# A change to a kernel

A Trainium2 kernel in Tile for eight cores. Each change is traced through the code before it is run; then its result is given, and at the end why.

## The inputs

From the reference program:

~~~python
kernel_name = 'mk_adj_preln_d2_adj_r2_941539'
~~~

The reference program's inputs, by name, type and shape, before any split over the cores:

~~~text
x: bfloat16 [5120, 64]
adj: bfloat16 [5120, 5120]
L0_gnn_W_u: bfloat16 [64, 64]
L0_gnn_diag_u: bfloat16 [2048]
L0_gnn_par_u: bfloat16 [2]
L0_gnn_W_i: bfloat16 [64, 64]
L0_gnn_diag_i: bfloat16 [3072]
L0_gnn_par_i: bfloat16 [2]
L0_gnn_ln_gamma: bfloat16 [64]
L0_gnn_ln_beta: bfloat16 [64]
L1_gnn_W1: bfloat16 [64, 64]
L1_gnn_wih1: bfloat16 [192, 64]
L1_gnn_whh1: bfloat16 [192, 64]
L1_gnn_bih1: bfloat16 [192]
L1_gnn_bhh1: bfloat16 [192]
L1_gnn_W2: bfloat16 [64, 64]
L1_gnn_wih2: bfloat16 [192, 64]
L1_gnn_whh2: bfloat16 [192, 64]
L1_gnn_bih2: bfloat16 [192]
L1_gnn_bhh2: bfloat16 [192]
~~~

## The kernel

This version passes the check below.

~~~python
import concourse.bass as bass
from concourse import mybir
from concourse.masks import make_identity
BF = mybir.dt.bfloat16
F32 = mybir.dt.float32
ACT = mybir.ActivationFunctionType
ALU = mybir.AluOpType
ENG = mybir.EngineType
G8 = [list(range(8))]
EPS = 1e-5
IN_FLIGHT = 3
BLKS = ((0, 1), (2, 3, 4))
NB = (2, 3)
CB = ((0, 128), (128, 320))
POS = {0: 0, 3: 128, 2: 256, 4: 384, 1: 512}
MOV = {(0, 0): (0, 128), (1, 0): (128, 320), (1, 1): (320, 512), (0, 1): (512, 640)}
PIECES = (
    ((0, 0, 128, 0, 0), (1, 0, 128, 1, 0)),
    ((3, 0, 128, 0, 128), (4, 0, 128, 1, 192), (2, 0, 64, 0, 256), (2, 64, 64, 1, 128)),
)
def input_shard_spec():
    c = ("core_a", "core_b", "hbm")
    return {"x": (c, None), "adj": (c, None)}
def bcast_rows(ap, n=128):
    return bass.AP(tensor=ap.tensor, offset=ap.offset, ap=[[0, n]] + list(ap.ap))
def flat(ap):
    return ap.rearrange("p b f -> p (b f)")
def kernel(tc, ins, outs):
    nc = tc.nc
    with tc.sbuf_pool(name="big", bufs=1) as big, tc.sbuf_pool(name="wk", bufs=1) as wk, tc.psum_pool(
        name="ps", bufs=1
    ) as psum:
        buf = {
            nm: [big.tile([128, 8, 64 * NB[c]], BF, name=f"{nm}{c}") for c in range(2)]
            for nm in ("rv", "tall", "h2all", "h1all", "oall")
        }
        with tc.manual_schedule(
            engines={ENG.PE, ENG.DVE, ENG.Activation, ENG.Pool, ENG.SP}
        ), tc.collective(
            replica_groups=G8, shared_outs=[t[:] for ts in buf.values() for t in ts], sems=10
        ) as cc:
            body(tc, nc, ins, outs[0], big, wk, psum, buf, cc)
def body(tc, nc, ins, out, big, wk, psum, buf, cc):
    x, adj = ins["x"], ins["adj"]
    sem = iter(cc.sems)
    def bank(tag, shape, dt=F32, name="pt"):
        return psum.tile(shape, dt, name=name, tag=tag)
    def exchange(dst, src, **kw):
        k = next(sem)
        n = cc.remote_dma_broadcast_einops(dst[:], src, remote_sem=k, **kw)
        cc.wait_inc(k, n, acquire=[dst[:]])
    def mm(o, a, b, start, stop=True):
        nc.tensor.matmul(o, lhsT=a, rhs=b, start=start, stop=stop, skip_group_check=True)
    AG = dict(repeat="R p f -> S p R f")
    def small(dst, src):
        nc.sync.dma_start(out=dst, in_=src)
    zz = wk.tile([128, 512], BF, name="zz")
    nc.vector.memset(zz[:], 0.0)
    epsc = wk.tile([128, 1], F32, name="epsc")
    nc.vector.memset(epsc[:], EPS)
    warm = wk.tile([128, 1], F32, name="warm")
    nc.scalar.activation(warm[:], epsc[:], ACT.Sqrt)
    xo = wk.tile([128, 5, 64], BF, name="xo")
    small(xo[:], x[:, :].rearrange("(b p) f -> p b f", p=128))
    dg = wk.tile([40, 128], BF, name="dg")
    W0 = wk.tile([128, 64], BF, name="W0")
    par = wk.tile([128, 4], BF, name="par")
    gb = wk.tile([128, 2, 64], BF, name="gb")
    brow = wk.tile([12, 2, 64], BF, name="brow")
    wl = [
        (wk.tile([64, 64], BF, name=f"W{l}"), wk.tile([64, 6, 2, 64], BF, name=f"wcat{l}")) for l in range(2)
    ]
    def dup(ap, outer):
        return bass.AP(tensor=ap.tensor, offset=ap.offset, ap=outer + [[0, 2], [1, 64]])
    def gru_small(l):
        jobs = [lambda: small(wl[l][0][:], ins[f"L1_gnn_W{l + 1}"][:, :])]
        for i, nm in enumerate(("wih", "whh")):
            for h in range(2):
                jobs.append(
                    lambda i=i, nm=nm, h=h: small(
                        wl[l][1][:, 3 * i : 3 * i + 3, h, :],
                        ins[f"L1_gnn_{nm}{l + 1}"][:, :].rearrange("(g o) d -> o g d", g=3),
                    )
                )
        for i, nm in enumerate(("bih", "bhh")):
            r = 6 * l + 3 * i
            jobs.append(
                lambda r=r, nm=nm: small(
                    brow[r : r + 3, :, :], dup(ins[f"L1_gnn_{nm}{l + 1}"][:], [[64, 3]])
                )
            )
        return jobs
    after = {
        0: [
            lambda: small(dg[0:16, :], ins["L0_gnn_diag_u"][:].rearrange("(g p) -> g p", p=128)),
            lambda: small(dg[16:40, :], ins["L0_gnn_diag_i"][:].rearrange("(g p) -> g p", p=128)),
            lambda: small(par[:, 0:2], bcast_rows(ins["L0_gnn_par_u"][:])),
            lambda: small(par[:, 2:4], bcast_rows(ins["L0_gnn_par_i"][:])),
        ],
        1: [
            lambda: small(W0[0:64, :], ins["L0_gnn_W_u"][:, :]),
            lambda: small(W0[64:128, :], ins["L0_gnn_W_i"][:, :]),
        ],
        4: [
            lambda: small(gb[:, 0, :], bcast_rows(ins["L0_gnn_ln_gamma"][:])),
            lambda: small(gb[:, 1, :], bcast_rows(ins["L0_gnn_ln_beta"][:])),
        ],
    }
    jobs = gru_small(0) + gru_small(1)
    for i in range(7):
        after[5 + i] = jobs[2 * i : 2 * i + 2]
    L = [[None] * 8 for _ in range(2)]
    adj_dmas = []
    for c in (1, 0):
        w, c0 = 128 * NB[c], 128 * BLKS[c][0]
        for S in range(8):
            t = big.tile([128, 5, w], BF, name=f"L{c}{S}")
            d = nc.sync.dma_start(
                out=t[:], in_=adj[:, 640 * S + c0 : 640 * S + c0 + w].rearrange("(b p) j -> p b j", p=128)
            )
            if len(adj_dmas) >= IN_FLIGHT:
                tc.add_manual_dep(
                    d.ins,
                    adj_dmas[-IN_FLIGHT].ins.name,
                    mybir.DependencyInfo(mybir.DependencyClass.Sync, mybir.DependencyReason.DATA),
                    reason="bound the loads in flight, so that exchanges get through",
                )
            for j in after.get(len(adj_dmas), ()):
                j()
            adj_dmas.append(d)
            L[c][S] = t
    ident = wk.tile([128, 128], BF, name="ident")
    make_identity(nc, ident[:])
    bd = [[wk.tile([128, 3, 128], BF, name=f"bd{l}{i}") for i in range(2)] for l in range(2)]
    for l in range(2):
        for i in range(2):
            nc.gpsimd.memset(bd[l][i][:], 0.0)
    D = wk.tile([128, 40], F32, name="D")
    mk = wk.tile([128, 40], F32, name="mk")
    for hf in range(2):
        sl = slice(64 * hf, 64 * hf + 64)
        nc.vector.memset(mk[sl, 0:16], 1.0 - hf)
        nc.vector.memset(mk[sl, 16:40], 1.0 * hf)
    pid = nc.vector.partition_id()
    def spin(o, n, start=True):
        for _ in range(n):
            nc.tensor.matmul(o, lhsT=zz[:, 0:128], rhs=zz[:, 0 : o.shape[-1]], start=start, stop=True, skip_group_check=True)
    dum0 = bank("p0", [128, 512], name="dum")
    spin(dum0[:], 8)
    def ln_stats(src, nm, n):
        st = wk.tile([128, n, 6], F32, name=f"st{nm}")
        mv = wk.tile([128, n, 2], F32, name=f"mv{nm}")
        rstd = wk.tile([128, n], F32, name=f"rstd{nm}")
        for b in range(n):
            nc.vector.bn_stats(out=st[:, b, :], in_=src[:, b, :])
        for b in range(n):
            nc.vector.bn_aggr(out=mv[:, b, :], in_=st[:, b, :])
        nc.scalar.activation(rstd[:], mv[:, :, 1], ACT.Sqrt, bias=epsc[:])
        return mv, rstd, wk.tile([128, n, 64], F32, name=f"xc{nm}")
    def ln_relu(src, nm, n, out, between=None):
        mv, rstd, u = ln_stats(src, nm, n)
        nc.vector.tensor_tensor(u[:], src[:], mv[:, :, 0:1].to_broadcast([128, n, 64]), ALU.subtract)
        if between:
            between()
        nc.vector.reciprocal(rstd[:], rstd[:])
        nc.vector.scalar_tensor_tensor(
            out, u[:], 0.0, rstd[:].unsqueeze(2).to_broadcast([128, n, 64]), ALU.max, ALU.mult
        )
        return rstd
    P = [big.tile([128, 8, 64 * NB[c]], BF, name=f"P{c}") for c in range(2)]
    AT = [[None] * 5 for _ in range(8)]
    cnt = [0, 0]
    def transposes(c, S, act):
        for i, b in enumerate(BLKS[c]):
            at = big.tile([128, 640], BF, name=f"AT{S}_{b}")
            pT = bank(f"T{cnt[0] % 3}", [128, 640], BF, name="pT")
            cnt[0] += 1
            for k in range(5):
                nc.tensor.transpose(
                    pT[:, POS[k] : POS[k] + 128], in_=L[c][S][:, k, 128 * i : 128 * i + 128], identity=ident[:]
                )
            if act[i]:
                nc.scalar.copy(at[:], pT[:])
            else:
                nc.vector.tensor_copy(at[:], pT[:])
            AT[S][b] = at
    def pass1(c, Ss):
        n = NB[c]
        tp = bank(f"t{cnt[1] % 2}", [128, len(Ss), n, 64], name="tp")
        cnt[1] += 1
        for s, S in enumerate(Ss):
            for i in range(n):
                for k in range(5):
                    mm(
                        tp[:, s, i, :],
                        L[c][S][:, k, 128 * i : 128 * i + 128],
                        e[:, k, :],
                        start=(s == 0 and i == 0 and k == 0),
                        stop=(k == 4),
                    )
        nc.vector.tensor_copy(P[c][:, Ss[0] : Ss[0] + len(Ss), :], tp[:].rearrange("p s b f -> p s (b f)"))
    def a2a(c):
        exchange(buf["rv"][c], P[c][:], rearrange="R p S f -> S p R f")
    def t_gather(c, tm):
        exchange(buf["tall"][c], tm[:], **AG)
    def tsum(c):
        ts = bank("p0", [128, 64 * NB[c]], name="tsum")
        for R in range(8):
            mm(ts[:], ident[:], buf["rv"][c][:, R, :], start=(R == 0), stop=(R == 7))
        tm = wk.tile([128, 64 * NB[c]], BF, name=f"tm{c}")
        nc.vector.tensor_copy(tm[:], ts[:])
        t_gather(c, tm)
    def tsum_pool(c):
        w, rv = 64 * NB[c], buf["rv"][c]
        a = wk.tile([128, 4, w], F32, name="tsa")
        tm = wk.tile([128, w], BF, name=f"tm{c}")
        nc.gpsimd.tensor_tensor(a[:], rv[:, 0:4, :], rv[:, 4:8, :], ALU.add)
        nc.gpsimd.tensor_tensor(a[:, 0:2, :], a[:, 0:2, :], a[:, 2:4, :], ALU.add)
        nc.gpsimd.tensor_tensor(tm[:], a[:, 0, :], a[:, 1, :], ALU.add)
        t_gather(c, tm)
    dgp = bank("hA", [128, 40], BF, name="dgp")
    nc.tensor.transpose(dgp[:], in_=dg[:], identity=ident[0:40, 0:40])
    pp = wk.tile([128, 2], F32, name="pp")
    sd = wk.tile([128, 5], F32, name="sd")
    mo = wk.tile([128, 5], F32, name="mo")
    hd = wk.tile([128, 5, 2, 64], BF, name="hd")
    h = hd[:, :, 0, :]
    ln_relu(xo, "x", 5, h, lambda: nc.vector.tensor_copy(mo[:], mk[:, bass.ds(pid * 5, 5)]))
    nc.vector.tensor_copy(hd[:, :, 1, :], h)
    parv = par[:].rearrange("p (a b) -> p a b", b=2)
    nc.vector.tensor_tensor(pp[:], parv[:, :, 0], parv[:, :, 1], ALU.mult)
    transposes(1, 0, (1, 1, 1))
    hTp0 = bank("hB", [128, 5, 128], BF, name="hTp0")
    for b in range(5):
        nc.tensor.transpose(hTp0[:, b, :], in_=hd[:, b].rearrange("p v f -> p (v f)"), identity=ident[:])
    hT0 = wk.tile([128, 5, 128], BF, name="hT0")
    nc.vector.tensor_tensor(hT0[:], hTp0[:], mo[:].unsqueeze(2).to_broadcast([128, 5, 128]), ALU.mult)
    nc.vector.tensor_scalar(D[:, 0:16], dgp[:, 0:16], pp[:, 0:1], None, ALU.mult)
    nc.vector.tensor_scalar(D[:, 16:40], dgp[:, 16:40], pp[:, 1:2], None, ALU.mult)
    nc.vector.tensor_copy(sd[:], D[:, bass.ds(pid * 5, 5)])
    transposes(1, 1, (1, 1, 1))
    ep = bank("hA", [128, 5, 64], name="ep")
    for b in range(5):
        mm(ep[:, b, :], hT0[:, b, :], W0[:], start=(b == 0))
    e = wk.tile([128, 5, 64], BF, name="e")
    for b in range(5):
        nc.vector.scalar_tensor_tensor(e[:, b, :], ep[:, b, :], sd[:, b : b + 1], h[:, b, :], ALU.mult, ALU.add)
    base = wk.tile([128, 5, 64], F32, name="base")
    nc.gpsimd.tensor_tensor(base[:], xo[:], h, ALU.add)
    nc.gpsimd.tensor_tensor(base[:], base[:], gb[:, 1:2, :].to_broadcast([128, 5, 64]), ALU.add)
    gru = []
    bst = wk.tile([128, 12], F32, name="bst")
    def prep1(l):
        W, wcat = wl[l]
        wTp = bank("p0", [128, 8, 64], BF, name="wTp")
        for g in range(6):
            nc.tensor.transpose(
                wTp[:, g, :], in_=wcat[:, g].rearrange("p a b -> p (a b)"), identity=ident[0:64, 0:64]
            )
        nc.tensor.transpose(wTp[0:64, 6, :], in_=W[:], identity=ident[0:64, 0:64])
        WT = wk.tile([64, 2, 64], BF, name=f"WT{l}")
        nc.scalar.copy(WT[:], wTp[0:64, 6:7, :].to_broadcast([64, 2, 64]))
        wiT = wk.tile([64, 192], BF, name=f"wiT{l}")
        nc.scalar.copy(wiT[:], wTp[0:64, 0:3, :].rearrange("p g o -> p (g o)"))
        for hf in range(2):
            sl = slice(64 * hf, 64 * hf + 64)
            nc.scalar.copy(bd[l][1][sl, :, sl], wTp[sl, 3:6, :])
        return WT, wiT
    def prep2(l, WT, wiT):
        bdi, bdh = bd[l]
        Wcp = bank("T2", [128, 3, 64], name="Wcp")
        mm(Wcp[:].rearrange("p g o -> p (g o)"), WT[:].rearrange("p a b -> p (a b)"), wiT[:], start=True)
        for hf in range(2):
            sl = slice(64 * hf, 64 * hf + 64)
            nc.scalar.copy(bdi[sl, :, sl], Wcp[sl, :, :])
    def prep_bias():
        bp = bank("p0", [128, 12], BF, name="bp")
        nc.tensor.transpose(bp[:], in_=brow[:].rearrange("p a b -> p (a b)"), identity=ident[0:12, 0:12])
        nc.scalar.copy(bst[:], bp[:])
        for l in range(2):
            bs = wk.tile([128, 5], F32, name=f"bs{l}")
            o = 6 * l
            nc.gpsimd.tensor_tensor(bs[:, 0:1], bst[:, o : o + 1], bst[:, o + 3 : o + 4], ALU.add)
            nc.gpsimd.tensor_tensor(bs[:, 2:3], bst[:, o + 1 : o + 2], bst[:, o + 4 : o + 5], ALU.add)
            nc.gpsimd.tensor_scalar(bs[:, 1:2], bs[:, 2:3], -1.0, None, ALU.mult)
            nc.gpsimd.tensor_copy(bs[:, 3:4], bst[:, o + 2 : o + 3])
            nc.gpsimd.tensor_copy(bs[:, 4:5], bst[:, o + 5 : o + 6])
            gru.append((bd[l][0], bd[l][1], bs))
    transposes(1, 2, (1, 0, 1))
    pass1(1, (0, 1))
    transposes(1, 3, (0, 1, 0))
    pass1(1, (2, 3))
    transposes(1, 4, (1, 0, 1))
    pass1(1, (4, 5))
    transposes(1, 5, (0, 1, 0))
    pass1(1, (6,))
    pass1(1, (7,))
    a2a(1)
    transposes(1, 6, (1, 0, 1))
    transposes(1, 7, (0, 1, 0))
    transposes(0, 0, (1, 0))
    pass1(0, (0, 1))
    tsum_pool(1)
    transposes(0, 1, (1, 0))
    transposes(0, 2, (1, 0))
    pass1(0, (2, 3))
    transposes(0, 3, (1, 0))
    prep_bias()
    pass1(0, (4, 5))
    transposes(0, 4, (1, 0))
    pass1(0, (6,))
    pass1(0, (7,))
    a2a(0)
    for S in (5, 6, 7):
        transposes(0, S, (1, 0))
    tall = buf["tall"]
    hh = [bank(f"h{'AB'[c]}", [128, NB[c], 64], name=f"hh{c}") for c in range(2)]
    def pass2(cin, co, first, last):
        for ko, k in enumerate(BLKS[co]):
            for S in range(8):
                for i, b in enumerate(BLKS[cin]):
                    mm(
                        hh[co][:, ko, :],
                        AT[S][b][:, POS[k] : POS[k] + 128],
                        tall[cin][:, S, 64 * i : 64 * i + 64],
                        start=(first and S == 0 and i == 0 and ko == 0),
                        stop=(last and S == 7 and b == BLKS[cin][-1]),
                    )
    tsum(0)
    pass2(1, 0, True, False)
    pass2(0, 0, False, True)
    pass2(1, 1, True, False)
    pass2(0, 1, False, True)
    x1 = [wk.tile([128, NB[c], 64], F32, name=f"x1{c}") for c in range(2)]
    hT = wk.tile([128, 320], BF, name="hT")
    h2 = [wk.tile([128, NB[c], 64], BF, name=f"h2{c}") for c in range(2)]
    for c in range(2):
        n, b0 = NB[c], BLKS[c][0]
        mv, rstd, u = ln_stats(hh[c], f"g{c}", n)
        for b in range(n):
            nc.vector.scalar_tensor_tensor(
                u[:, b, :], hh[c][:, b, :], mv[:, b, 0:1], gb[:, 0, :], ALU.subtract, ALU.mult
            )
        nc.vector.reciprocal(rstd[:], rstd[:])
        for b in range(n):
            nc.vector.scalar_tensor_tensor(
                x1[c][:, b, :], u[:, b, :], rstd[:, b : b + 1], base[:, b0 + b, :], ALU.mult, ALU.add
            )
        if c == 1:
            w0 = prep1(0)
        rs2 = ln_relu(x1[c], f"y{c}", n, h2[c][:])
        exchange(buf["h2all"][c], flat(h2[c][:]), **AG)
    nc.scalar.activation(warm[:], rs2[:, 0:1], ACT.Sigmoid)
    ov = out[:, :].rearrange("(s b p) f -> p s b f", p=128, b=5)
    hall = buf["h2all"]
    W = [CB[c][1] - CB[c][0] for c in range(2)]
    for l in range(2):
        bdi, bdh, bs = gru[l]
        hTn = wk.tile([128, 320], BF, name="hTn") if l == 0 else None
        sp = [bank(("hA", "hB")[c], [128, W[c]], name=f"sp{c}") for c in range(2)]
        def agg(cin, co, S, i, b):
            for hf in range(2):
                m0, m1 = MOV[co, hf]
                mm(
                    sp[co][64 * hf : 64 * hf + 64, :],
                    hall[cin][:, S, 64 * i : 64 * i + 64],
                    AT[S][b][:, m0:m1],
                    start=(cin == 0 and S == 0 and i == 0),
                    stop=(cin == 1 and S == 7 and i == NB[1] - 1),
                )
        for S in range(8):
            for i, b in enumerate(BLKS[0]):
                for co in range(2):
                    agg(0, co, S, i, b)
        if l == 0:
            hTp = bank("T2", [128, 320], name="hTp")
            for c in range(2):
                for b, p0, w, hf, c0 in PIECES[c]:
                    mm(
                        hTp[64 * hf : 64 * hf + 64, c0 : c0 + w],
                        h2[c][:, b - BLKS[c][0], :],
                        ident[:, p0 : p0 + w],
                        start=(c == 0),
                    )
            nc.vector.tensor_copy(hT[:], hTp[:])
        if l == 0:
            prep2(0, *w0)
            w1 = prep1(1)
        rz = [bank(("T0", "T1")[c], [128, 2, W[c]], name=f"rz{c}") for c in range(2)]
        nn = [bank(("t0", "t1")[c], [128, 2, W[c]], name=f"nn{c}") for c in range(2)]
        def gh(c):
            cs = slice(*CB[c])
            for g, (d, i) in enumerate(((rz, 0), (rz, 1), (nn, 0))):
                mm(d[c][:, i, :], bdh[:, g, :], hT[:, cs], start=(i == 0), stop=False)
        def gi(c, copy):
            sT = wk.tile([128, W[c]], BF, name=f"sT{l}{c}")
            copy(sT[:], sp[c][:])
            for g, (d, i) in enumerate(((rz, 0), (rz, 1), (nn, 1))):
                mm(d[c][:, i, :], bdi[:, g, :], sT[:], start=False)
        def gates(c):
            cs, w, v = slice(*CB[c]), W[c], f"{l}{c}"
            r = wk.tile([128, w], BF, name="r" + v)
            nc.scalar.activation(r[:], rz[c][:, 0, :], ACT.Sigmoid, bias=bs[:, 0:1])
            q = wk.tile([128, w], F32, name="q" + v)
            nc.vector.scalar_tensor_tensor(q[:], nn[c][:, 0, :], bs[:, 4:5], r[:], ALU.add, ALU.mult)
            nc.vector.tensor_tensor(q[:], q[:], nn[c][:, 1, :], ALU.add)
            z = wk.tile([128, w], BF, name="z" + v)
            nc.scalar.activation(z[:], rz[c][:, 1, :], ACT.Sigmoid, bias=bs[:, 2:3])
            omz = wk.tile([128, w], BF, name="omz" + v)
            nc.scalar.activation(omz[:], rz[c][:, 1, :], ACT.Sigmoid, bias=bs[:, 1:2], scale=-1.0)
            nt = wk.tile([128, w], BF, name="n" + v)
            nc.scalar.activation(nt[:], q[:], ACT.Tanh, bias=bs[:, 3:4])
            zh = wk.tile([128, w], BF, name="zh" + v)
            nc.vector.tensor_tensor(zh[:], z[:], hT[:, cs], ALU.mult)
            no = wk.tile([128, w], BF, name="no" + v)
            nc.vector.tensor_tensor(no[:], nt[:], omz[:], ALU.mult)
            return zh, no
        def to_rows(c, nat, src, k):
            for pi, (b, p0, pw, hf, c0) in enumerate(PIECES[c]):
                mm(
                    nat[p0 : p0 + pw, b - BLKS[c][0], :],
                    src[:, c0 - CB[c][0] : c0 - CB[c][0] + pw],
                    ident[:, 64 * hf : 64 * hf + 64],
                    start=(k == 0 and pi == 0),
                    stop=(k == 1),
                )
        def finish(c, nat, zh, no):
            cs, n = slice(*CB[c]), NB[c]
            if l == 0:
                h1 = wk.tile([128, n, 64], BF, name=f"h1{c}")
                nc.vector.tensor_relu(h1[:], nat[:])
                exchange(buf["h1all"][c], flat(h1[:]), **AG)
            else:
                o = wk.tile([128, n, 64], BF, name=f"o{c}")
                nc.vector.scalar_tensor_tensor(o[:], nat[:], 0.0, x1[c][:], ALU.max, ALU.add)
                oall = buf["oall"][c]
                exchange(oall, flat(o[:]), **AG)
                for i, b in enumerate(BLKS[c]):
                    nc.sync.dma_start(out=ov[:, :, b], in_=oall[:, :, 64 * i : 64 * i + 64])
        gh(0)
        gh(1)
        fi, se = (0, 1) if l == 0 else (1, 0)
        jb = [(S, i, b) for S in range(8) for i, b in enumerate(BLKS[1])]
        for t in jb:
            agg(1, fi, *t)
        for t in jb[:8]:
            agg(1, se, *t)
        gi(fi, nc.vector.tensor_copy)
        zh0, no0 = gates(fi)
        nat0 = bank("p0", [128, NB[fi], 64], name="nat")
        for t in jb[8:20]:
            agg(1, se, *t)
        to_rows(fi, nat0, zh0, 0)
        for t in jb[20:]:
            agg(1, se, *t)
        to_rows(fi, nat0, no0, 1)
        finish(fi, nat0, zh0, no0)
        gi(se, nc.scalar.copy)
        zh1, no1 = gates(se)
        if l == 0:
            prep2(1, *w1)
        nat1 = bank("T2", [128, NB[se], 64], name="nat")
        to_rows(se, nat1, zh1, 0)
        to_rows(se, nat1, no1, 1)
        finish(se, nat1, zh1, no1)
        if l == 0:
            for c, zh, no in ((fi, zh0, no0), (se, zh1, no1)):
                cs = slice(*CB[c])
                nc.vector.tensor_tensor(hTn[:, cs], zh[:], no[:], ALU.add)
                nc.vector.tensor_relu(hTn[:, cs], hTn[:, cs])
            hT, hall = hTn, buf["h1all"]
~~~

## The check

Each version is built for the chip and then run in the instruction-level simulator with its race detector on. The run must end, and the outputs must be finite and agree with the reference within bounds. A version can fail by a data race, a semaphore race, a deadlock, NaN or inf, wrong values, a read of memory that it has not written, or a refusal by the build. The simulator fills memory that was never written with NaN and refuses most reads of bytes that still belong to an earlier tile. Tile gives a tile its slot at its first write; tiles of one tag take their slots in the order in which the code first writes them, while other ready work may be reordered; a deadlock over slots is found when the kernel is built.

## Change 1, to the kernel above

~~~diff
--- before.py
+++ after.py
@@ -12,11 +12,11 @@
 BLKS = ((0, 1), (2, 3, 4))
 NB = (2, 3)
 CB = ((0, 128), (128, 320))
-POS = {0: 0, 3: 128, 2: 256, 4: 384, 1: 512}
+POS = {0: 0, 2: 128, 3: 256, 4: 384, 1: 512}
 MOV = {(0, 0): (0, 128), (1, 0): (128, 320), (1, 1): (320, 512), (0, 1): (512, 640)}
 PIECES = (
     ((0, 0, 128, 0, 0), (1, 0, 128, 1, 0)),
-    ((3, 0, 128, 0, 128), (4, 0, 128, 1, 192), (2, 0, 64, 0, 256), (2, 64, 64, 1, 128)),
+    ((2, 0, 128, 0, 128), (4, 0, 128, 1, 192), (3, 0, 64, 0, 256), (3, 64, 64, 1, 128)),
 )
 def input_shard_spec():
     c = ("core_a", "core_b", "hbm")
@@ -52,6 +52,13 @@
     def mm(o, a, b, start, stop=True):
         nc.tensor.matmul(o, lhsT=a, rhs=b, start=start, stop=stop, skip_group_check=True)
     AG = dict(repeat="R p f -> S p R f")
+    def after_ins(i, earlier):
+        tc.add_manual_dep(
+            i.ins,
+            earlier.ins.name,
+            mybir.DependencyInfo(mybir.DependencyClass.Sync, mybir.DependencyReason.DATA),
+            reason="order of the transfers",
+        )
     def small(dst, src):
         nc.sync.dma_start(out=dst, in_=src)
     zz = wk.tile([128, 512], BF, name="zz")
@@ -106,9 +113,7 @@
             lambda: small(gb[:, 1, :], bcast_rows(ins["L0_gnn_ln_beta"][:])),
         ],
     }
-    jobs = gru_small(0) + gru_small(1)
-    for i in range(7):
-        after[5 + i] = jobs[2 * i : 2 * i + 2]
+    after[15] = gru_small(0) + gru_small(1)
     L = [[None] * 8 for _ in range(2)]
     adj_dmas = []
     for c in (1, 0):
@@ -119,12 +124,7 @@
                 out=t[:], in_=adj[:, 640 * S + c0 : 640 * S + c0 + w].rearrange("(b p) j -> p b j", p=128)
             )
             if len(adj_dmas) >= IN_FLIGHT:
-                tc.add_manual_dep(
-                    d.ins,
-                    adj_dmas[-IN_FLIGHT].ins.name,
-                    mybir.DependencyInfo(mybir.DependencyClass.Sync, mybir.DependencyReason.DATA),
-                    reason="bound the loads in flight, so that exchanges get through",
-                )
+                after_ins(d, adj_dmas[-IN_FLIGHT])
             for j in after.get(len(adj_dmas), ()):
                 j()
             adj_dmas.append(d)
@@ -216,7 +216,8 @@
         tm = wk.tile([128, w], BF, name=f"tm{c}")
         nc.gpsimd.tensor_tensor(a[:], rv[:, 0:4, :], rv[:, 4:8, :], ALU.add)
         nc.gpsimd.tensor_tensor(a[:, 0:2, :], a[:, 0:2, :], a[:, 2:4, :], ALU.add)
-        nc.gpsimd.tensor_tensor(tm[:], a[:, 0, :], a[:, 1, :], ALU.add)
+        d = nc.gpsimd.tensor_tensor(tm[:], a[:, 0, :], a[:, 1, :], ALU.add)
+        after_ins(d, adj_dmas[-2])
         t_gather(c, tm)
     dgp = bank("hA", [128, 40], BF, name="dgp")
     nc.tensor.transpose(dgp[:], in_=dg[:], identity=ident[0:40, 0:40])
@@ -274,7 +275,7 @@
             sl = slice(64 * hf, 64 * hf + 64)
             nc.scalar.copy(bdi[sl, :, sl], Wcp[sl, :, :])
     def prep_bias():
-        bp = bank("p0", [128, 12], BF, name="bp")
+        bp = bank("T2", [128, 12], BF, name="bp")
         nc.tensor.transpose(bp[:], in_=brow[:].rearrange("p a b -> p (a b)"), identity=ident[0:12, 0:12])
         nc.scalar.copy(bst[:], bp[:])
         for l in range(2):
@@ -305,25 +306,28 @@
     transposes(0, 2, (1, 0))
     pass1(0, (2, 3))
     transposes(0, 3, (1, 0))
-    prep_bias()
     pass1(0, (4, 5))
     transposes(0, 4, (1, 0))
     pass1(0, (6,))
+    transposes(0, 5, (1, 0))
     pass1(0, (7,))
     a2a(0)
-    for S in (5, 6, 7):
+    for S in (6, 7):
         transposes(0, S, (1, 0))
     tall = buf["tall"]
-    hh = [bank(f"h{'AB'[c]}", [128, NB[c], 64], name=f"hh{c}") for c in range(2)]
+    hA = bank("hA", [128, 2, 64], name="hh")
+    hh = {0: hA[:, 0, :], 1: hA[:, 1, :]}
+    for b, tag in ((2, "t0"), (3, "t1"), (4, "hB")):
+        hh[b] = bank(tag, [128, 64], name="hh")[:]
     def pass2(cin, co, first, last):
-        for ko, k in enumerate(BLKS[co]):
+        for k in BLKS[co]:
             for S in range(8):
                 for i, b in enumerate(BLKS[cin]):
                     mm(
-                        hh[co][:, ko, :],
+                        hh[k],
                         AT[S][b][:, POS[k] : POS[k] + 128],
                         tall[cin][:, S, 64 * i : 64 * i + 64],
-                        start=(first and S == 0 and i == 0 and ko == 0),
+                        start=(first and S == 0 and i == 0 and k != 1),
                         stop=(last and S == 7 and b == BLKS[cin][-1]),
                     )
     tsum(0)
@@ -336,136 +340,211 @@
     h2 = [wk.tile([128, NB[c], 64], BF, name=f"h2{c}") for c in range(2)]
     for c in range(2):
         n, b0 = NB[c], BLKS[c][0]
-        mv, rstd, u = ln_stats(hh[c], f"g{c}", n)
+        st = wk.tile([128, n, 6], F32, name=f"stg{c}")
+        mv = wk.tile([128, n, 2], F32, name=f"mvg{c}")
+        rstd = wk.tile([128, n], F32, name=f"rstdg{c}")
+        u = wk.tile([128, n, 64], F32, name=f"ug{c}")
+        def center(b):
+            nc.vector.scalar_tensor_tensor(
+                u[:, b, :], hh[b0 + b], mv[:, b, 0:1], gb[:, 0, :], ALU.subtract, ALU.mult
+            )
         for b in range(n):
-            nc.vector.scalar_tensor_tensor(
-                u[:, b, :], hh[c][:, b, :], mv[:, b, 0:1], gb[:, 0, :], ALU.subtract, ALU.mult
-            )
+            nc.vector.bn_stats(out=st[:, b, :], in_=hh[b0 + b])
+            nc.vector.bn_aggr(out=mv[:, b, :], in_=st[:, b, :])
+            if b < n - 1:
+                center(b)
+        nc.scalar.activation(rstd[:], mv[:, :, 1], ACT.Sqrt, bias=epsc[:])
+        center(n - 1)
         nc.vector.reciprocal(rstd[:], rstd[:])
         for b in range(n):
             nc.vector.scalar_tensor_tensor(
                 x1[c][:, b, :], u[:, b, :], rstd[:, b : b + 1], base[:, b0 + b, :], ALU.mult, ALU.add
             )
         if c == 1:
+            prep_bias()
             w0 = prep1(0)
         rs2 = ln_relu(x1[c], f"y{c}", n, h2[c][:])
         exchange(buf["h2all"][c], flat(h2[c][:]), **AG)
     nc.scalar.activation(warm[:], rs2[:, 0:1], ACT.Sigmoid)
-    ov = out[:, :].rearrange("(s b p) f -> p s b f", p=128, b=5)
-    hall = buf["h2all"]
     W = [CB[c][1] - CB[c][0] for c in range(2)]
-    for l in range(2):
+    hall = (buf["h2all"], buf["h1all"])
+    hTs = (hT, wk.tile([128, 320], BF, name="hTn"))
+    x1d = [nc.dram_tensor(f"x1d{c}", [128 * NB[c], 64], F32)[:, :] for c in range(2)]
+    x1p = [wk.tile([128, NB[c], 64], F32, name=f"x1p{c}") for c in range(2)]
+    class Layer:
+        pass
+    def layer(l):
+        y = Layer()
         bdi, bdh, bs = gru[l]
-        hTn = wk.tile([128, 320], BF, name="hTn") if l == 0 else None
-        sp = [bank(("hA", "hB")[c], [128, W[c]], name=f"sp{c}") for c in range(2)]
+        y.sp = [bank(("T0", "T1")[c], [128, W[c]], name=f"sp{c}") for c in range(2)]
         def agg(cin, co, S, i, b):
             for hf in range(2):
                 m0, m1 = MOV[co, hf]
                 mm(
-                    sp[co][64 * hf : 64 * hf + 64, :],
-                    hall[cin][:, S, 64 * i : 64 * i + 64],
+                    y.sp[co][64 * hf : 64 * hf + 64, :],
+                    hall[l][cin][:, S, 64 * i : 64 * i + 64],
                     AT[S][b][:, m0:m1],
                     start=(cin == 0 and S == 0 and i == 0),
                     stop=(cin == 1 and S == 7 and i == NB[1] - 1),
                 )
-        for S in range(8):
-            for i, b in enumerate(BLKS[0]):
-                for co in range(2):
-                    agg(0, co, S, i, b)
-        if l == 0:
-            hTp = bank("T2", [128, 320], name="hTp")
-            for c in range(2):
-                for b, p0, w, hf, c0 in PIECES[c]:
-                    mm(
-                        hTp[64 * hf : 64 * hf + 64, c0 : c0 + w],
-                        h2[c][:, b - BLKS[c][0], :],
-                        ident[:, p0 : p0 + w],
-                        start=(c == 0),
-                    )
-            nc.vector.tensor_copy(hT[:], hTp[:])
-        if l == 0:
-            prep2(0, *w0)
-            w1 = prep1(1)
-        rz = [bank(("T0", "T1")[c], [128, 2, W[c]], name=f"rz{c}") for c in range(2)]
-        nn = [bank(("t0", "t1")[c], [128, 2, W[c]], name=f"nn{c}") for c in range(2)]
+        y.agg = agg
+        def psum():
+            y.rz = [bank(("hA", "hB")[c], [128, 2, W[c]], name=f"rz{c}") for c in range(2)]
+            y.nn = [bank(("t0", "t1")[c], [128, 2, W[c]], name=f"nn{c}") for c in range(2)]
         def gh(c):
             cs = slice(*CB[c])
-            for g, (d, i) in enumerate(((rz, 0), (rz, 1), (nn, 0))):
-                mm(d[c][:, i, :], bdh[:, g, :], hT[:, cs], start=(i == 0), stop=False)
+            for g, (d, i) in enumerate(((y.rz, 0), (y.rz, 1), (y.nn, 0))):
+                mm(d[c][:, i, :], bdh[:, g, :], hTs[l][:, cs], start=(i == 0), stop=False)
         def gi(c, copy):
             sT = wk.tile([128, W[c]], BF, name=f"sT{l}{c}")
-            copy(sT[:], sp[c][:])
-            for g, (d, i) in enumerate(((rz, 0), (rz, 1), (nn, 1))):
+            y.last = copy(sT[:], y.sp[c][:])
+            for g, (d, i) in enumerate(((y.rz, 0), (y.rz, 1), (y.nn, 1))):
                 mm(d[c][:, i, :], bdi[:, g, :], sT[:], start=False)
-        def gates(c):
-            cs, w, v = slice(*CB[c]), W[c], f"{l}{c}"
-            r = wk.tile([128, w], BF, name="r" + v)
-            nc.scalar.activation(r[:], rz[c][:, 0, :], ACT.Sigmoid, bias=bs[:, 0:1])
-            q = wk.tile([128, w], F32, name="q" + v)
-            nc.vector.scalar_tensor_tensor(q[:], nn[c][:, 0, :], bs[:, 4:5], r[:], ALU.add, ALU.mult)
-            nc.vector.tensor_tensor(q[:], q[:], nn[c][:, 1, :], ALU.add)
-            z = wk.tile([128, w], BF, name="z" + v)
-            nc.scalar.activation(z[:], rz[c][:, 1, :], ACT.Sigmoid, bias=bs[:, 2:3])
-            omz = wk.tile([128, w], BF, name="omz" + v)
-            nc.scalar.activation(omz[:], rz[c][:, 1, :], ACT.Sigmoid, bias=bs[:, 1:2], scale=-1.0)
-            nt = wk.tile([128, w], BF, name="n" + v)
-            nc.scalar.activation(nt[:], q[:], ACT.Tanh, bias=bs[:, 3:4])
-            zh = wk.tile([128, w], BF, name="zh" + v)
-            nc.vector.tensor_tensor(zh[:], z[:], hT[:, cs], ALU.mult)
-            no = wk.tile([128, w], BF, name="no" + v)
-            nc.vector.tensor_tensor(no[:], nt[:], omz[:], ALU.mult)
-            return zh, no
-        def to_rows(c, nat, src, k):
-            for pi, (b, p0, pw, hf, c0) in enumerate(PIECES[c]):
+        y.psum, y.gh, y.gi = psum, gh, gi
+        T = {}
+        for c in range(2):
+            for nm, dt in (("r", BF), ("q", F32), ("z", BF), ("omz", BF), ("n", BF), ("zh", BF), ("no", BF)):
+                T[nm, c] = wk.tile([128, W[c]], dt, name=f"{nm}{l}{c}")
+        def sig(c):
+            nc.scalar.activation(T["r", c][:], y.rz[c][:, 0, :], ACT.Sigmoid, bias=bs[:, 0:1])
+            nc.scalar.activation(T["z", c][:], y.rz[c][:, 1, :], ACT.Sigmoid, bias=bs[:, 2:3])
+            nc.scalar.activation(T["omz", c][:], y.rz[c][:, 1, :], ACT.Sigmoid, bias=bs[:, 1:2], scale=-1.0)
+        def q(c):
+            t = T["q", c]
+            nc.vector.scalar_tensor_tensor(t[:], y.nn[c][:, 0, :], bs[:, 4:5], T["r", c][:], ALU.add, ALU.mult)
+            nc.vector.tensor_tensor(t[:], t[:], y.nn[c][:, 1, :], ALU.add)
+        def tanh(c):
+            nc.scalar.activation(T["n", c][:], T["q", c][:], ACT.Tanh, bias=bs[:, 3:4])
+        def zh(c):
+            nc.vector.tensor_tensor(T["zh", c][:], T["z", c][:], hTs[l][:, slice(*CB[c])], ALU.mult)
+        def no(c):
+            nc.vector.tensor_tensor(T["no", c][:], T["n", c][:], T["omz", c][:], ALU.mult)
+        y.sig, y.q, y.tanh, y.zh, y.no = sig, q, tanh, zh, no
+        y.T = T
+        def to_rows(c, nat, k):
+            src, c00 = T[("zh", "no")[k], c], CB[c][0]
+            if l == 0:
+                pieces = [
+                    (b - BLKS[c][0], p0, pw, hf, slice(c0 - c00, c0 - c00 + pw)) for b, p0, pw, hf, c0 in PIECES[c]
+                ]
+            else:
+                n = NB[c]
+                pieces = [
+                    (b, 64 * hf, 64, hf, slice(b, b + 63 * n + 1, n)) for b in range(n) for hf in range(2)
+                ]
+            for pi, (b, p0, pw, hf, cs) in enumerate(pieces):
                 mm(
-                    nat[p0 : p0 + pw, b - BLKS[c][0], :],
-                    src[:, c0 - CB[c][0] : c0 - CB[c][0] + pw],
+                    nat[p0 : p0 + pw, b, :],
+                    src[:, cs],
                     ident[:, 64 * hf : 64 * hf + 64],
                     start=(k == 0 and pi == 0),
                     stop=(k == 1),
                 )
-        def finish(c, nat, zh, no):
-            cs, n = slice(*CB[c]), NB[c]
-            if l == 0:
-                h1 = wk.tile([128, n, 64], BF, name=f"h1{c}")
-                nc.vector.tensor_relu(h1[:], nat[:])
-                exchange(buf["h1all"][c], flat(h1[:]), **AG)
-            else:
-                o = wk.tile([128, n, 64], BF, name=f"o{c}")
-                nc.vector.scalar_tensor_tensor(o[:], nat[:], 0.0, x1[c][:], ALU.max, ALU.add)
-                oall = buf["oall"][c]
-                exchange(oall, flat(o[:]), **AG)
-                for i, b in enumerate(BLKS[c]):
-                    nc.sync.dma_start(out=ov[:, :, b], in_=oall[:, :, 64 * i : 64 * i + 64])
-        gh(0)
-        gh(1)
-        fi, se = (0, 1) if l == 0 else (1, 0)
-        jb = [(S, i, b) for S in range(8) for i, b in enumerate(BLKS[1])]
-        for t in jb:
-            agg(1, fi, *t)
-        for t in jb[:8]:
-            agg(1, se, *t)
-        gi(fi, nc.vector.tensor_copy)
-        zh0, no0 = gates(fi)
-        nat0 = bank("p0", [128, NB[fi], 64], name="nat")
-        for t in jb[8:20]:
-            agg(1, se, *t)
-        to_rows(fi, nat0, zh0, 0)
-        for t in jb[20:]:
-            agg(1, se, *t)
-        to_rows(fi, nat0, no0, 1)
-        finish(fi, nat0, zh0, no0)
-        gi(se, nc.scalar.copy)
-        zh1, no1 = gates(se)
-        if l == 0:
-            prep2(1, *w1)
-        nat1 = bank("T2", [128, NB[se], 64], name="nat")
-        to_rows(se, nat1, zh1, 0)
-        to_rows(se, nat1, no1, 1)
-        finish(se, nat1, zh1, no1)
-        if l == 0:
-            for c, zh, no in ((fi, zh0, no0), (se, zh1, no1)):
-                cs = slice(*CB[c])
-                nc.vector.tensor_tensor(hTn[:, cs], zh[:], no[:], ALU.add)
-                nc.vector.tensor_relu(hTn[:, cs], hTn[:, cs])
-            hT, hall = hTn, buf["h1all"]
+        y.to_rows = to_rows
+        return y
+    JA = [(S, i, b) for S in range(8) for i, b in enumerate(BLKS[0])]
+    JB = [(S, i, b) for S in range(8) for i, b in enumerate(BLKS[1])]
+    def a_in(y, lo, hi):
+        for t in JA[lo:hi]:
+            for co in range(2):
+                y.agg(0, co, *t)
+    def b_in(y, co, lo, hi):
+        for t in JB[lo:hi]:
+            y.agg(1, co, *t)
+    def h1_out(c, nat):
+        h1 = wk.tile([128, NB[c], 64], BF, name=f"h1{c}")
+        nc.vector.tensor_relu(h1[:], nat[:])
+        exchange(buf["h1all"][c], flat(h1[:]), **AG)
+    def o_out(c, nat):
+        o = wk.tile([128, NB[c], 64], BF, name=f"o{c}")
+        nc.vector.scalar_tensor_tensor(o[:], nat[:], 0.0, x1p[c][:], ALU.max, ALU.add)
+        oall = buf["oall"][c]
+        exchange(oall, flat(o[:]), **AG)
+        n, b0 = NB[c], BLKS[c][0]
+        ov = out[:, :].rearrange("(s r) f -> s r f", s=8)[:, 128 * b0 : 128 * (b0 + n), :]
+        nc.sync.dma_start(out=ov.rearrange("s (p b) f -> p s (b f)", b=n), in_=oall[:])
+    def nat_bank(c, tag):
+        return bank(tag, [128, NB[c], 64], name="nat")
+    y = layer(0)
+    a_in(y, 0, 8)
+    prep2(0, *w0)
+    a_in(y, 8, 16)
+    hTp = bank("T2", [128, 320], name="hTp")
+    for c in range(2):
+        for b, p0, w, hf, c0 in PIECES[c]:
+            mm(
+                hTp[64 * hf : 64 * hf + 64, c0 : c0 + w],
+                h2[c][:, b - BLKS[c][0], :],
+                ident[:, p0 : p0 + w],
+                start=(c == 0),
+            )
+    nc.vector.tensor_copy(hT[:], hTp[:])
+    w1 = prep1(1)
+    y.psum()
+    y.gh(0)
+    y.gh(1)
+    b_in(y, 0, 0, 24)
+    b_in(y, 1, 0, 4)
+    y.gi(0, nc.vector.tensor_copy)
+    for c in range(2):
+        st = nc.sync.dma_start(out=x1d[c].rearrange("(b p) f -> p b f", p=128), in_=x1[c][:])
+        after_ins(st, y.last)
+        ld = nc.sync.dma_start(out=x1p[c][:], in_=x1d[c].rearrange("(p b) f -> p b f", b=NB[c]))
+        after_ins(ld, st)
+    y.sig(0)
+    y.q(0)
+    y.tanh(0)
+    y.zh(0)
+    y.no(0)
+    nat0 = nat_bank(0, "p0")
+    b_in(y, 1, 4, 18)
+    y.to_rows(0, nat0, 0)
+    b_in(y, 1, 18, 24)
+    y.to_rows(0, nat0, 1)
+    h1_out(0, nat0)
+    y.gi(1, nc.scalar.copy)
+    y.sig(1)
+    y.q(1)
+    y.tanh(1)
+    y.zh(1)
+    y.no(1)
+    prep2(1, *w1)
+    nat1 = nat_bank(1, "T2")
+    y2 = layer(1)
+    a_in(y2, 0, 4)
+    y.to_rows(1, nat1, 0)
+    a_in(y2, 4, 6)
+    y.to_rows(1, nat1, 1)
+    h1_out(1, nat1)
+    for c in range(2):
+        cs = slice(*CB[c])
+        nc.vector.tensor_tensor(hTs[1][:, cs], y.T["zh", c][:], y.T["no", c][:], ALU.add)
+        nc.vector.tensor_relu(hTs[1][:, cs], hTs[1][:, cs])
+    y = y2
+    a_in(y, 6, 16)
+    y.psum()
+    y.gh(0)
+    y.gh(1)
+    b_in(y, 1, 0, 24)
+    b_in(y, 0, 0, 5)
+    y.gi(1, nc.vector.tensor_copy)
+    y.sig(1)
+    y.q(1)
+    y.zh(1)
+    b_in(y, 0, 5, 24)
+    y.gi(0, nc.scalar.copy)
+    y.tanh(1)
+    y.no(1)
+    y.sig(0)
+    nat1 = nat_bank(1, "p0")
+    y.to_rows(1, nat1, 0)
+    y.to_rows(1, nat1, 1)
+    y.q(0)
+    o_out(1, nat1)
+    y.tanh(0)
+    y.zh(0)
+    y.no(0)
+    nat0 = nat_bank(0, "T2")
+    y.to_rows(0, nat0, 0)
+    y.to_rows(0, nat0, 1)
+    o_out(0, nat0)
~~~

### Trace

1. The diff, in order:
 - `POS`/`PIECES`: blocks 2 and 3 swap places in the AT columns and transposed pieces.
 - `after_ins`: wraps the manual dependency; the adjacency loop uses it.
 - `after[15]`: all 14 small GRU loads move behind the last adjacency load.
 - `tsum_pool`: its last add depends on `adj_dmas[-2]`.
 - `prep_bias`: bank p0 becomes T2, and the call moves to just before `prep1(0)`.
 - Transposes of S=5 move before `pass1(0, (7,))`.
 - `hh`: blocks 0 and 1 in hA, block 2 in t0, block 3 in t1, block 4 in hB; start flags follow.
 - LN after pass 2 is split per block (`center`).
 - GRU becomes `layer(l)`: `sp` in T0/T1, `rz` in hA/hB, `nn` in t0/t1, `nat` in p0/T2. Layer 1 work starts inside layer 0's tail.
 - `x1d`/`x1p`: x1 goes through DRAM to a row-interleaved layout.
 - `to_rows`: layer 1 gets strided pieces; `o_out` stores with a `(p b)` layout.

2. Do `POS`, `MOV` and `PIECES` still agree? For co=1, half 0 takes AT columns 128:320, which is block 2 whole and block 3 rows 0-63. `PIECES` has `(2, 0, 128, 0, 128)` and `(3, 0, 64, 0, 256)`, the same order. Half 1 takes 320:512, block 3 rows 64-127 then block 4; the pieces are `(3, 64, 64, 1, 128)` and `(4, 0, 128, 1, 192)`. They agree. Half 0 now holds chunk rows 0..191 and half 1 rows 192..383, in row order.

3. Loads. `adj_dmas` has lengths 0..15 at lookup, so `after[15]` fires once, on the last trip, and all 14 loads are issued. Their first readers are `prep_bias`, now later, and `prep1`. The dependency on `adj_dmas[-2]` points from a Pool add to a load traced earlier, whose own chain goes only to earlier loads. No cycle.

4. Pass 2 flags: `start=(first and S == 0 and i == 0 and k != 1)`. k=0 clears hA over all 128 partitions; k=1 has clear bits at columns 64..127 and overwrites. k=2,3,4 each start in their own bank. `pass2(0, ...)` has first=False and accumulates. This closes. t0 and t1 were last read by the pass-1 copies, which precede.

5. Tag order. T2: transposes, `bp`, `Wcp`, `hTp`, `Wcp`, layer 0 `nat1`, layer 1 `nat0`. p0: `tsum`, two `wTp`, layer 0 `nat0`, layer 1 `nat1`. T0/T1: transposes, `sp`, then layer 1 `sp`, whose first write in `a_in(y2, 0, 4)` follows `y.gi(0, ...)` and `y.gi(1, ...)`, the readers of the old ones. Layer 1's `y.psum()` tiles are first written after `sig(1)` and `q(1)` were issued, and those depend only on earlier work. Eight tags, largest use 1536 B in a 2 KiB bank. No slot cycle is visible.

6. Could `a_in(y2, 0, 4)` ahead of `y.to_rows(1, nat1, 0)` block across cores? It needs `h1all[0]`, sent by `h1_out(0, nat0)` on every core before that core reaches it. No core's send waits for layer 1. Ten exchanges still match `sems=10`: a2a 2, gather 2, h2 2, h1 2, o 2.

7. Layer 1 row layout. `slice(b, b + 63 * n + 1, n)` for n=3, b=2 gives columns 2,5,...,191: 64 columns, inside 192. Output partition 64·hf+j, slot b holds row 192·hf + 3j + b = 3(64·hf+j)+b. `x1p` is read as `(p b) f`, row 3p+b, and the output store uses `(p b)` too. n=2 gives 128·hf+2j+b, again 2p+b. Layout agrees. `x1d`: the store depends on `y.last`, and the load carries a Sync dependency on the store, so the DRAM bytes land before they are read.

8. PSUM flags in `to_rows`: `start=(k == 0 and pi == 0)`. Does that one start cover the tile? In layer 0 the first piece is `(0, 0, 128, ...)` or `(2, 0, 128, ...)`: 128 output partitions, so all four quadrants clear. In layer 1 the pieces are `(b, 64 * hf, 64, hf, ...)`. pi=0 is b=0, hf=0: `nat[0:64, 0, :]`. pi=1 is b=0, hf=1: `nat[64:128, 0, :]` with start False. The PSUM page of the Trainium skill says `first_mm` clears the 2 KiB bank only over the 32-partition quadrants the matmul writes. Partitions 64-127 are therefore never cleared by this group.

9. What do quadrants 2 and 3 hold? Layer 1 `nat1` is in p0. Its previous user is layer 0 `nat0`, [128, 2, 64]: its start cleared everything, then its writes set the bits of columns 0..127 on all partitions, with layer 0's h1 before relu as data. No start touches p0 after that. So layer 1 pieces pi=1 (columns 0..63) and pi=3 (columns 64..127) add onto old values. Piece pi=5, columns 128..191, should find clear bits, since layer 0's start cleared the bank and only columns 0..127 were written.

10. Layer 1 `nat0` is in T2, after layer 0 `nat1` [128, 3, 64], which set columns 0..191. pi=1 and pi=3 of the two-block tile, columns 0..127 on partitions 64-127, again add onto layer 0's `nat1`. k=1 then accumulates properly on the wrong base.

11. Does anything else clear those bits? VectorE's reads, `tensor_relu` and `scalar_tensor_tensor`, do not alter them by the same page, and no transpose goes into p0 or T2 between the users: `prep1(1)` precedes `nat0`, and `prep2(1, *w1)` precedes `nat1`. Releasing a tile is not a TensorE write.

12. Where does it show? `o_out` computes max(nat, 0) + x1p. For partitions 64-127 nat is the right value plus an unrelated layer 0 state. The stale data are finite. All columns read by the vector engine have been written by the new tile's own matmuls, so a NaN or an unwritten read is less likely than a wrong sum.

13. Other flags: `agg` starts for both halves at S=0, i=0; `hTp` starts both halves at c=0; `gh` writes 128 partitions. All sound; only layer 1 `to_rows` is not.

14. Weighing: races, slots, exchanges and the new layout close. The fault is the single start in layer 1 `to_rows`, certain on every schedule because the tag order fixes the previous user of each bank. Half of the partitions of `nat` accumulate onto layer 0's result. The forecast is finite, wrong outputs; a refusal of the accumulate as a read of an earlier tile's bytes is the lesser possibility.

Verdict before the run: it gives wrong values (chance of passing: 9 in 100).

### Result

The version read memory that it had not written, or went out of bounds.

~~~text
concourse.bass_interp.WorkerFailure: Worker process crashed during simulation: 1 (exit code 1), 2 (exit code 1), 3 (exit code 1), 4 (exit code 1), 5 (exit code 1), 6 (exit code 1), 7 (exit code 1), 8 (exit code 1)
Worker 1 raised RuntimeError: Attempt to read data for psum tensor nat_1622 (id: 80) accessed memory that's potentially conflicting with
- nat_1332 (line 47, id: 71)
(The other workers' errors are in this exception's `raised`, and on stderr.)
~~~

## Trying a fix

Steps 8 and 9 found it. Worker 1's `nat_1622` (id 80) is likely layer 1's `nat1` in p0, and `nat_1332` (id 71) layer 0's `nat0`: nine `bank` calls separate them. Layer 1 needs a start on each half; `b == 0` also covers step 10's T2 case.

~~~diff
--- before.py
+++ after.py
@@ -438,5 +438,5 @@
                     src[:, cs],
                     ident[:, 64 * hf : 64 * hf + 64],
-                    start=(k == 0 and pi == 0),
+                    start=(k == 0 and b == 0),
                     stop=(k == 1),
                 )
~~~

In layer 1 the two pieces with b 0 now clear partitions 0-63 and 64-127 before any other piece writes there; later blocks overwrite and k=1 accumulates. In layer 0 only the first piece has local b 0, so nothing changes there. No space, tile or exchange is added. The remaining risk is in the code after the crash, the last `o_out` calls and their stores, whose layout step 7 recounts as consistent. Chance of passing: 88 in 100.

The patched version passed the check.

The run confirms that starts on both halves let the check pass. It does not test p0 and T2 apart. The tile names rest on a count of `bank` calls: eight lie between the two, not nine, and counted from the first call the two are the 71st and the 80th, as the message's ids are. The patched version was not run on a chip. The patch cures the fault. It adds no order and gives up no overlap or part of the change, and its one line serves both layers, so no other place needs mending.

## Why change 1 failed

The PSUM page of the Trainium skill gives the deciding rule: `first_mm` clears the written bits only in the quadrants its matmul writes. Before the change both layers used `PIECES`, whose first piece for either c writes 128 partitions, so one start cleared all four quadrants. By the same page a chip would be harmed, adding layer 0's values silently on partitions 64-127 (not run).

The trace in hindsight. Steps 8 to 11 reached the cause. Step 12 went wrong: "All columns read by the vector engine have been written by the new tile's own matmuls, so a NaN or an unwritten read is less likely than a wrong sum." It looked for the read only in `o_out`. An accumulating matmul reads its destination, and step 9 had already found pi=1 adding to the old tile's values. The check's own text says the simulator "refuses most reads of bytes that still belong to an earlier tile", and here that refusal comes at pi=1, before any sum reaches an output. Step 14 ranked it as "the lesser possibility". Step 12's "For partitions 64-127 nat is the right value plus an unrelated layer 0 state" is also too broad: by step 9, columns 128..191 of the three-block tile find clear bits and are overwritten.

Step 5 is also off: "largest use 1536 B" omits `dum0`, `[128, 512]` in F32, which is 2048 B in p0; its list for p0 omits it too. It still fits one bank, so nothing follows.

Step 6's "No core's send waits for layer 1" is too broad: both `o_out` exchanges send layer 1's result, and `h1_out(1, nat1)` reads what `to_rows` writes behind `a_in(y2, 0, 4)` in the code. Only the send that `a_in(y2, 0, 4)` needs, that of `h1_out(0, nat0)`, has to be free of layer 1, and it is.

To carry over. When a change splits a matmul group's first output into pieces on fewer partitions, check that a start covers every 32-partition quadrant of the bank that the group writes. On a reused bank, count a matmul without that start as a read of the earlier tile wherever the written bits are still set.
